# A change to a kernel

A Trainium2 kernel in Tile. Each change is traced through the code before it is run; then its result is given, and at the end why.

## The inputs

From the reference program:

~~~python
kernel_name = 'mk_decoder_preln_d1_seqx_r2_2b562a'
~~~

The reference program's inputs, by name, type and shape:

~~~text
x: float32 [2, 2048, 512]
ctx_1024: float32 [2, 128, 512]
mask_SxS2_bk0: bool [2048, 128]
L0_attn_w_fc: float32 [512, 512]
L0_attn_w_proj: float32 [512, 512]
L0_attn_ln_g: float32 [512]
L0_attn_ln_b: float32 [512]
L0_xattn_Wq: float32 [512, 1024]
L0_xattn_Wk: float32 [512, 1024]
L0_xattn_Wv: float32 [512, 1024]
L0_xattn_Wo: float32 [1024, 512]
L0_ffn_gate_w: float32 [512, 32]
L0_ffn_shared_gate_w: float32 [512, 1024]
L0_ffn_shared_up_w: float32 [512, 1024]
L0_ffn_shared_down_w: float32 [1024, 512]
L0_ffn_routed_gate_w: float32 [32, 512, 1024]
L0_ffn_routed_up_w: float32 [32, 512, 1024]
L0_ffn_routed_down_w: float32 [32, 1024, 512]
~~~

## The kernel

This version passes the check below. Parts that the changes do not touch are left out, as marked.

~~~python
import concourse.bass as bass
import concourse.tile as tile
from concourse import mybir
from contextlib import ExitStack, contextmanager
from itertools import chain, cycle
from concourse.bass import ds
F32 = mybir.dt.float32
FR = mybir.dt.float32r
BF = mybir.dt.bfloat16
I32 = mybir.dt.int32
U32 = mybir.dt.uint32
U8 = mybir.dt.uint8
A = mybir.AluOpType
AF = mybir.ActivationFunctionType
AX = mybir.AxisListType
EN = mybir.EngineType
PSUM = bass.MemoryType.PSUM
DRAM = bass.MemoryType.DRAM
T = 4096
C = 512
E = 32
FI = 1024
EPS = 1e-5
FLT_MAX = 3.4028234663852886e38
CAP = [448, 384] + [256] * 5 + [192] * 4 + [128] * 13 + [64] * 8
BLOCKS = [-(-c // 128) for c in CAP]
BASE = [sum(BLOCKS[:r]) for r in range(E)]
NB = sum(BLOCKS)
NOV = 64
NBLK = NB + NOV
PAIRS = 3
def f32(ap):
    return ap.bitcast(F32)
class Ctx:
    SLOTS = {"A": 8, "B": 8, "C": 6, "D": 6, "E": 4, "F": 8, "G": 4, "H": 3, "I": 2, "J": 2, "K": 2}
    def __init__(self, tc, stack):
        self.tc, self.nc = tc, tc.nc
        enter = stack.enter_context
        self.c = enter(tc.tile_pool(name="c", bufs=1))
        self.sm = enter(tc.tile_pool(name="sm", bufs=3))
        self.raw = enter(tc.tile_pool(name="raw", bufs=6))
        self.W = enter(tc.tile_pool(name="W", bufs=45))
        self.a = enter(tc.tile_pool(name="a", bufs=1))
        self.ps = enter(tc.tile_pool(name="ps", bufs=2, space=PSUM))
    def tile(self, tag, name, dt=F32, shape=(128, 512)):
        return self.a.tile(list(shape), dt, name=name, tag=tag, bufs=self.SLOTS[tag])
    def piece(self, name, shape=(128, 512)):
        return self.W.tile(list(shape), FR, name=name, tag="W")
    def bank(self, tag, name, shape=(128, 512)):
        return self.ps.tile(list(shape), F32, name=name, tag=tag)
    def small(self, name, n=1, dt=F32, bufs=3):
        return self.sm.tile([128, n], dt, name=name, tag=name, bufs=bufs)
    def after(self, *instructions):
        stack = ExitStack()
        for i in instructions:
            stack.enter_context(self.tc.issue_after(i.ins))
        return stack
@contextmanager
def later(g, n):
    g.tc.cur_priority += n
    yield
    g.tc.cur_priority -= n
def split(g, hi, lo, src, lo_engine=None, hi_engine=None):
    if isinstance(lo_engine, cycle):
        lo_engine = next(lo_engine)
    if hi_engine is None:
        g.nc.scalar.copy(hi, src)
    else:
        hi_engine.tensor_copy(hi, src)
    (lo_engine or g.nc.vector).tensor_tensor(lo, src, f32(hi), A.subtract)
def split_steps(g, dram, hi, lo, lo_engine=None):
    for k in range(len(hi)):
        at = 0
        for h, l in zip(hi[k], lo[k]):
            n = h.shape[-1]
            raw = g.raw.tile([128, n], F32, name="raw", tag="raw")
            g.nc.sync.dma_start(raw[:], dram[k * 128:(k + 1) * 128, at:at + n])
            split(g, h, l, raw[:], lo_engine)
            at += n
        if at > 256 or k % 2:
            yield
def weight_steps(g, dram, nk, width, name, lo_engine=None):
    hi, lo = ([[g.piece(name + z)[:] for _ in range(width // 512)] for _ in range(nk)] for z in "hl")
    yield from split_steps(g, dram, hi, lo, lo_engine)
    return hi, lo
def part(w, k, c):
    return w[k][c // 4][:, c % 4 * 128:c % 4 * 128 + 128]
def run(steps):
    try:
        while True:
            next(steps)
    except StopIteration as end:
        return end.value
def rstd(g, var, n, name):
    nc = g.nc
    ve, r0, t, r = (g.small(name + z, n) for z in ("v", "p", "t", "r"))
    nc.vector.tensor_scalar(ve[:], var, EPS, None, A.add)
    g.pow = nc.gpsimd.tensor_tensor(r0[:], ve[:], g.mhalf[:, 0:n], A.pow)
    nc.vector.scalar_tensor_tensor(t[:], r0[:], -0.5, ve[:], A.mult, A.mult)
    nc.vector.tensor_tensor(t[:], t[:], r0[:], A.mult)
    nc.vector.scalar_tensor_tensor(r[:], t[:], 1.5, r0[:], A.add, A.mult)
    return r
def ln_stats(g, xs, name):
    nc = g.nc
    n = len(xs)
    mv = g.sm.tile([128, n, 2], F32, name=name + "m", tag=name + "m")
    for i, x in enumerate(xs):
        s6 = g.small(name + "s", 6)
        nc.vector.bn_stats(s6[:], x)
        nc.vector.bn_aggr(mv[:, i, :], s6[:])
        yield
    return mv, rstd(g, mv[:, :, 1], n, name)
def normalise(g, out, x, mv, rs, i):
    return g.nc.vector.tensor_scalar(out, x, mv[:, i, 0:1], rs[:, i:i + 1], A.subtract, A.mult)
def three(terms):
    (wh, wl), (xh, xl) = terms
    return (wl, xh), (wh, xl), (wh, xh)
def context_steps(g, ctxT, wk, wv, wq, wo, kst, vst):
    nc = g.nc
    pool = nc.gpsimd
    wk2 = yield from weight_steps(g, wk, 4, 1024, "wk", pool)
    ctx = [[g.piece("ctx", (128, 2, 256)) for _ in range(2)] for _ in range(2)]
    c2 = [[c[k // 2][:, k % 2, :] for k in range(4)] for c in ctx]
    yield from split_steps(g, ctxT, *([[c] for c in cs] for cs in c2), pool)
    ks = [g.piece("ks", (128, 2, 256))[:] for _ in range(2)]
    vs = [g.piece("vs", (128, 2, 128))[:] for _ in range(2)]
    for k in ks:
        nc.gpsimd.memset(f32(k), 0.0)
    yield
    for p in range(8):
        o = g.bank("P4", "ck", (128, 256))
        n = 0
        for k in range(4):
            for w, c in three((wk2, c2)):
                nc.tensor.matmul(o[:], part(w, k, p), c[k], start=n == 0, stop=n == 11)
                n += 1
        for b in range(2):
            s = ks[b]
            for h in range(2):
                r = slice(64 * h, 64 * h + 64)
                col = slice(128 * h, 128 * h + 128)
                split(g, s[r, 0, col], s[r, 1, col], o[r, b * 128:(b + 1) * 128])
            nc.sync.dma_start(kst[b, :, p, :, :], f32(s))
        yield
    for c in range(2):
        v = yield from weight_steps(g, wv[:, c * 512:(c + 1) * 512], 4, 512, "wv", pool)
        for b in range(2):
            o = g.bank("P4", "cv")
            n = 0
            for k in range(4):
                for w, x in three((v, c2)):
                    nc.tensor.matmul(o[:], x[k][:, b * 128:(b + 1) * 128], w[k][0], start=n == 0, stop=n == 11)
                    n += 1
            for i in range(4):
                s = vs[i % 2]
                for h in range(2):
                    halves = [s[:, h, 0:64], s[:, h, 64:128]]
                    split(g, halves[h], halves[1 - h], o[:, i * 128 + 64 * h:i * 128 + 64 * h + 64])
                nc.sync.dma_start(vst[b, :, 4 * c + i, :, :], f32(s))
            yield
    g.wq2 = yield from weight_steps(g, wq, 4, 1024, "wq", pool)
    g.wo2 = yield from weight_steps(g, wo, 8, 512, "wo", pool)
def stage0(g, x, wfcT, wpT, lnT, x1, background):
    nc = g.nc
    NT = T // 512
    LAG = 7
    gb = g.c.tile([128, 2, 4], F32, name="gb")
    with later(g, 20):
        nc.sync.dma_start(gb[:], lnT)
    ys, qs = {}, {}
    def prep(t):
        rows = [slice(t * 512 + s * 128, t * 512 + s * 128 + 128) for s in range(4)]
        xt = [g.tile("G", "xt") for _ in rows]
        for v, r in zip(xt, rows):
            nc.sync.dma_start(v[:], x[r, :])
        yield
        mv = g.sm.tile([128, 4, 2], F32, name="am", tag="am")
        for i, v in enumerate(xt):
            s6 = g.small("as", 6)
            nc.vector.bn_stats(s6[:], v[:])
            nc.vector.bn_aggr(mv[:, i, :], s6[:])
            yield
        ve, r0, tt, rs, of = (g.small("a" + z, 8) for z in "vptro")
        nc.vector.tensor_scalar(ve[:, 0:4], mv[:, :, 1], EPS, None, A.add)
        nc.vector.tensor_scalar(ve[:, 4:8], mv[:, :, 1], 1.0 + EPS, EPS * EPS, A.mult, A.add)
        power = nc.gpsimd.tensor_tensor(r0[:], ve[:], g.mhalf[:], A.pow)
        nc.vector.scalar_tensor_tensor(tt[:], r0[:], -0.5, ve[:], A.mult, A.mult)
        nc.vector.tensor_tensor(tt[:], tt[:], r0[:], A.mult)
        nc.vector.scalar_tensor_tensor(rs[:], tt[:], 1.5, r0[:], A.add, A.mult)
        mean = mv[:, :, 0].unsqueeze(1).to_broadcast([128, 2, 4])
        nc.vector.scalar_tensor_tensor(of[:].rearrange("p (a n) -> p a n", a=2), mean, -1.0,
                                       rs[:].rearrange("p (a n) -> p a n", a=2), A.mult, A.mult)
        if t > 0:
            yield
        ys[t] = []
        for i, v in enumerate(xt):
            y = g.tile("C", "y")
            if t == 0 and i % 2:
                g.first = nc.vector.tensor_scalar(y[:], v[:], mv[:, i, 0:1], rs[:, 4 + i:5 + i], A.subtract, A.mult)
            else:
                nc.scalar.activation(y[:], v[:], AF.Identity, bias=of[:, 4 + i:5 + i], scale=rs[:, 4 + i:5 + i])
            ys[t].append(y)
            if i % 2:
                yield
        sc = g.small("bv", 4)
        nc.vector.tensor_scalar(sc[:], rs[:, 0:4], 1.0, None, A.add)
        for i, v in enumerate(xt):
            with g.after(power):
                nc.gpsimd.tensor_scalar(v[:], v[:], sc[:, i:i + 1], of[:, i:i + 1], A.mult, A.add)
            nc.sync.dma_start(x1[rows[i], :], v[:])
            if i % 2:
                yield
    def prep_head(t, h):
        pt = g.bank("P4", "pt")
        for s in range(4):
            nc.tensor.transpose(pt[:, s * 128:(s + 1) * 128], ys[t][s][:, h * 128:(h + 1) * 128], g.ident)
        g.q = nc.scalar.activation(pt[:], pt[:], AF.Identity, bias=gb[:, 1, h:h + 1], scale=gb[:, 0, h:h + 1])
        qh, ql = g.tile("E", "qh", FR), g.tile("F", "ql", FR)
        split(g, qh[:], ql[:], pt[:])
        qs[t, h] = (qh, ql)
    run(prep(0))
    steps = weight_steps(g, wfcT, 4, 512, "kw", cycle((nc.vector, nc.gpsimd)))
    with g.after(g.first):
        kw = run(steps)
    prep_head(0, 0)
    prep_head(0, 1)
    with g.after(g.q):
        vw = run(weight_steps(g, wpT, 4, 512, "vw"))
    prep_head(0, 2)
    prep_head(0, 3)
    P, oT, cur = {}, {}, {}
    def av(t, h, kt):
        p = P.pop((t, h, kt))
        if kt == 0:
            cur["o"] = g.bank("P3", "o")
        o = cur["o"]
        j, rb = divmod(kt, 4)
        for n, (w, y) in enumerate(three(([part(v, rb, j) for v in vw], p))):
            nc.tensor.matmul(o[:], w, y[:], start=kt == 0 and n == 0, stop=kt == 15 and n == 2)
        if kt < 15:
            return
        oT[h] = g.tile("D", "oT")
        nc.scalar.copy(oT[h][:], o[:])
        if h < 3:
            return
        for s in range(4):
            rows = x1[t * 512 + s * 128:t * 512 + s * 128 + 128, :]
            b = g.tile("IJ"[s % 2] if t < NT - 1 else "G", "b")
            nc.sync.dma_start(b[:], rows)
            pt = g.bank("P4", "pt")
            for hh in range(4):
                nc.tensor.transpose(pt[:, hh * 128:(hh + 1) * 128], oT[hh][:, s * 128:(s + 1) * 128], g.ident)
            nc.vector.tensor_tensor(b[:], pt[:], b[:], A.add)
            nc.sync.dma_start(rows, b[:])
    steps = [(t, h, kt) for t in range(NT) for h in range(4) for kt in range(16)]
    marks = []
    for i, (t, h, kt) in enumerate(steps):
        if h == 0 and kt == 2 and t + 1 < NT:
            todo = prep(t + 1)
            next(todo)
        if t + 1 < NT and (h > 0 or kt > 6) and kt % 2:
            with g.after(*marks):
                next(todo, None)
        if t > 0 and h > 0 and kt % 8 == 6:
            with g.after(*marks):
                next(background, None)
        if h > 0 and t + 1 < NT and kt == 12:
            prep_head(t + 1, h - 1)
        if h == 0 and t > 0 and kt == 8:
            prep_head(t, 3)
        s = g.bank(("P1", "P2")[kt % 2], "s")
        j, rb = divmod(kt, 4)
        for n, (w, y) in enumerate(three(([part(k, j, rb) for k in kw], qs[t, h]))):
            nc.tensor.matmul(s[:], w, y[:], start=n == 0, stop=n == 2)
        if i >= LAG:
            av(*steps[i - LAG])
        r = g.tile("K", "rl")
        m0 = nc.scalar.activation(r[:], s[:], AF.Relu)
        apart = i % 8 in (1, 3, 5, 6, 7)
        p = g.tile("H", "p") if apart else s
        m1 = nc.vector.tensor_tensor(p[:], s[:], r[:], A.mult)
        marks = [m0, m1]
        if (t, h, kt) == (NT - 1, 2, 0):
            g.marks = marks
        ph, pl = g.tile("A", "ph", FR), g.tile("B", "pl", FR)
        split(g, ph[:], pl[:], p[:], nc.gpsimd if apart else None, nc.vector if i % 8 == 2 else None)
        P[t, h, kt] = (ph, pl)
    run(background)
    for st in steps[len(steps) - LAG:]:
        av(*st)
def place(t):
    at = t // 4 * 4 + t % 2 * 2 + t % 4 // 2
    return slice(at * 256, at * 256 + 256)
def stage1(g, x1, mask, kst, vst, gate, x2, zT, zF, xs, ef, background):
    nc = g.nc
    NT = T // 256
    yT, Q, PP, PT, V, Z = {}, {}, {}, {}, {}, {}
    def transposed(rows, name, tags="BBEF", banks=("P4", "P4")):
        hi, lo = [], []
        for c in range(2):
            pt = g.bank(banks[c], "tr", (128, 2, 256))
            for k in range(2):
                for s in range(2):
                    nc.tensor.transpose(pt[:, k, s * 128:(s + 1) * 128], rows[s][:, (2 * c + k) * 128:(2 * c + k + 1) * 128], g.ident)
            hi.append(g.tile(tags[c], name + "h", FR, (128, 2, 256)))
            lo.append(g.tile(tags[2 + c], name + "l", FR, (128, 2, 256)))
            split(g, hi[c][:], lo[c][:], pt[:])
        return hi, lo
    def prep(t):
        xt = []
        for s in range(2):
            v = g.raw.tile([128, 512], F32, name="xt", tag="raw")
            nc.sync.dma_start(v[:], x1[t * 256 + s * 128:t * 256 + s * 128 + 128, :])
            xt.append(v)
        mk = g.a.tile([128, 2, 128], U8, name="mk", tag="mk", bufs=2)
        tm = t % 8
        nc.sync.dma_start(mk[:].rearrange("p a n -> p (a n)").bitcast(I32), mask[:, tm * 64:tm * 64 + 64])
        yield
        mv, rs = run(ln_stats(g, [v[:] for v in xt], "a"))
        for i, v in enumerate(xt):
            normalise(g, v[:], v[:], mv, rs, i)
        m = g.a.tile([128, 2, 128], F32, name="m", tag="m", bufs=2)
        nc.vector.tensor_scalar(m[:], mk[:], 1.0, FLT_MAX, A.subtract, A.mult)
        yield
        yT[t] = (*transposed(xt, "y", banks=("P4", "P4") if t else ("P1", "P2")), m)
    with g.after(*g.marks):
        run(prep(0))
    wq2, wo2 = g.wq2, g.wo2
    kt = [g.piece("kt", (128, 2, 256)) for _ in range(8)]
    vt = [g.piece("vt", (128, 2, 2, 128)) for _ in range(4)]
    gw = g.tile("C", "gw", FR, (128, 4, 2 * E))
    graw = g.raw.tile([128, 4, E], F32, name="graw", tag="raw")
    nc.sync.dma_start(graw[:], gate)
    split(g, gw[:, :, 0:E], gw[:, :, E:2 * E], graw[:])
    def load_k(b, q4):
        for p in (2 * q4, 2 * q4 + 1):
            nc.sync.dma_start(f32(kt[p][:]), kst[b, :, p, :, :])
    def load_v(b, q4):
        nc.sync.dma_start(f32(vt[q4][:]), vst[b, :, 2 * q4:2 * q4 + 2, :, :])
    for q4 in range(4):
        load_k(0, q4)
        load_v(0, q4)
    def queries(t, q4):
        hi, lo, m = yT[t]
        o = g.bank("P2", "q", (128, 2, 256))
        for i in range(2):
            p = 2 * q4 + i
            n = 0
            for k in range(4):
                for w, y in three((wq2, (hi, lo))):
                    nc.tensor.matmul(o[:, i, :], part(w, k, p), y[k // 2][:, k % 2, :], start=n == 0, stop=n == 11)
                    n += 1
        qh, ql = g.tile("J", "qh", FR, (128, 2, 256)), g.tile("K", "ql", FR, (128, 2, 256))
        split(g, qh[:], ql[:], o[:])
        Q[t, q4] = (qh, ql)
    def scores(t, q4):
        q2 = Q.pop((t, q4))
        m = yT[t][2]
        out = []
        for s in range(2):
            o = g.bank("P3", "sc")
            for i in range(2):
                p = 2 * q4 + i
                for n, (kk, q) in enumerate(three(((kt[p][:, 0, :], kt[p][:, 1, :]), q2))):
                    nc.tensor.matmul(o[:, i * 256:(i + 1) * 256], q[:, i, s * 128:(s + 1) * 128], kk, start=n == 0, stop=n == 2)
            e = g.tile("A", "e")
            mx, nm, su, ri = (g.small(z, 4, bufs=6) for z in ("mx", "nm", "su", "ri"))
            for h in range(4):
                hs = slice(h * 128, (h + 1) * 128)
                nc.vector.tensor_tensor_reduce(out=e[:, hs], in0=o[:, hs], in1=m[:, s, :], scale=1.0, scalar=-FLT_MAX,
                                               op0=A.add, op1=A.max, accum_out=mx[:, h:h + 1])
            with later(g, 40):
                nc.vector.tensor_scalar(nm[:], mx[:], -0.125, None, A.mult)
                for h in range(4):
                    hs = slice(h * 128, (h + 1) * 128)
                    nc.scalar.activation(e[:, hs], e[:, hs], AF.Exp, bias=nm[:, h:h + 1], scale=0.125, accum_out=su[:, h:h + 1])
                nc.vector.reciprocal(ri[:], su[:])
                e4 = e[:].rearrange("p (h n) -> p h n", h=4)
                nc.gpsimd.tensor_tensor(e4, e4, ri[:].unsqueeze(2).to_broadcast([128, 4, 128]), A.mult)
            out.append(e)
        PP[t, q4] = out
    def turn(t, q4):
        e = PP.pop((t, q4))
        PT[t, q4] = []
        for i in range(2):
            pt = g.bank("P4", "pt", (128, 2, 256))
            for h in range(2):
                for s in range(2):
                    hs = slice((2 * i + h) * 128, (2 * i + h + 1) * 128)
                    nc.tensor.transpose(pt[:, h, s * 128:(s + 1) * 128], e[s][:, hs], g.ident)
            p2 = g.tile("HB"[i], "ph", FR, (128, 2, 256)), g.tile("IA"[i], "pl", FR, (128, 2, 256))
            split(g, p2[0][:], p2[1][:], pt[:])
            PT[t, q4].append(p2)
    def values(t, q4, h):
        p2 = PT[t, q4]
        if h == 0:
            V[t, q4] = g.raw.tile([128, 2, 256], F32, name="v", tag="raw")
        v = V[t, q4]
        av = g.bank("P2", "av", (128, 2, 256))
        for i in range(2):
            for n, x_ in enumerate(p2[i][::-1]):
                nc.tensor.matmul(av[:, i, :], vt[q4][:, i, h, :], x_[:, h, :], start=n == 0, stop=n == 1)
        at, other = slice(64 * h, 64 * h + 64), slice(64 - 64 * h, 128 - 64 * h)
        nc.scalar.copy(v[at], av[other])
        nc.vector.tensor_tensor(v[at], av[at], v[at], A.add)
        if h == 0:
            return
        del PT[t, q4]
        vh, vl = g.tile("C", "vh", FR, (128, 2, 256)), g.tile("D", "vl", FR, (128, 2, 256))
        split(g, vh[:], vl[:], v[:], nc.gpsimd)
        V[t, q4] = (vh, vl)
    def outputs(t, q4):
        if q4 == 0:
            Z[t] = [g.bank("P1", "wo") for _ in range(2)]
        v2 = V.pop((t, q4))
        for s in range(2):
            for i in range(2):
                p = 2 * q4 + i
                for n, (w, y) in enumerate(three((wo2, v2))):
                    nc.tensor.matmul(Z[t][s][:], y[:, i, s * 128:(s + 1) * 128], w[p][0], start=p == 0 and n == 0, stop=p == 7 and n == 2)
    def finish(t):
        z = []
        rows = [slice(t * 256 + s * 128, t * 256 + s * 128 + 128) for s in range(2)]
        for s in range(2):
            v = g.tile("G", "xr")
            nc.sync.dma_start(v[:], x1[rows[s], :])
            z.append(v)
        yield
        for s, o in enumerate(Z.pop(t)):
            nc.vector.tensor_tensor(z[s][:], o[:], z[s][:], A.add)
            nc.sync.dma_start(x2[rows[s], :], z[s][:])
        yield
        mv, rs = run(ln_stats(g, [v[:] for v in z], "b"))
        for i, v in enumerate(z):
            if t >= NT - 2:
                z[i] = g.W.tile([128, 512], F32, name="zn", tag="W")
            normalise(g, z[i][:], v[:], mv, rs, i)
        yield
        z2 = transposed(z, "z", "BBEF" if t < NT - 2 else "JJKK")
        for i in range(2):
            for c in range(2):
                nc.sync.dma_start(zT[i, :, 2 * c:2 * c + 2, place(t)], f32(z2[i][c][:]))
        with later(g, 40):
            for c in range(2 if t > 3 else 0):
                v = g.tile("D", "zf", F32, (128, 2, 256))
                nc.gpsimd.tensor_tensor(v[:], f32(z2[0][c][:]), f32(z2[1][c][:]), A.add)
                nc.sync.dma_start(zF[:, 2 * c:2 * c + 2, place(t)], v[:])
        yield
# ... lines 449 to 454 left out
        ls = g.a.tile([2 * E, 256], F32, name="ls", tag="ls", bufs=1)
# ... lines 456 to 460 left out
        l = g.sm.tile([128, 2, E], F32, name="l", tag="l", bufs=2)
        nc.vector.tensor_copy(l[:], lg[:, :, E:2 * E])
        nc.vector.tensor_tensor(l[:], lg[:, :, 0:E], l[:], A.add)
        m8 = g.sm.tile([128, 2, 8], F32, name="m8", tag="m8")
        i8 = g.sm.tile([128, 2, 8], U32, name="i8", tag="i8")
# ... lines 466 to 473 left out
        for s in range(2):
            nc.scalar.activation(z[s][:], z[s][:], AF.Copy, scale=sg[:, s:s + 1])
            nc.sync.dma_start(xs[rows[s], :], z[s][:])
    steps = [(t, q4) for t in range(NT) for q4 in range(4)]
    pre, post = {}, {}
    def at(i):
        return steps[i] if 0 <= i < len(steps) else None
    def go(d, k, make):
        if 0 <= k < NT:
            if k not in d:
                d[k] = make(k)
            next(d[k], None)
    for _ in range(2):
        go(pre, 1, prep)
    queries(0, 0)
    for i in range(4 * NT + 12):
# ... lines 490 to 505 left out
        if i % 4 != 1:
            go(pre, (i + 2) // 4 + 1, prep)
        for after in (7, 8, 8, 9, 10, 11):
            if i >= after and (i - after) % 4 == 0:
                go(post, (i - after) // 4, finish)
        for _ in range({4 * NT - 2: 5, 4 * NT + 2: 3}.get(i, 0)):
            next(background)
    run(background)
def bc(ap, axis, n):
    k = ap.shape[-1]
    return ap.unsqueeze(axis).to_broadcast([128, n, k] if axis == 1 else [128, k, n])
def route(g, ef, tab, tri, lists, ids, plan, idx):
    nc = g.nc
    V = nc.vector
    room = []
    def small(name, dt=F32, n=E):
        if not room or room[-1][1] + n > 512:
            room.append([g.raw.tile([128, 512], F32, name="small", tag="raw"), 0])
        v, at = room[-1]
        room[-1][1] += n
        return v[:, at:at + n].bitcast(dt)
    def big(name, tag="K"):
        return g.tile(tag, "R_" + name, BF, (128, E, E))
    def table(name, a, b, op, c=None, op2=None, tag="K"):
        w = big(name, tag)
        V.tensor_tensor(w[:], a, b, op)
        if c is not None:
            V.tensor_tensor(w[:], w[:], c, op2)
        return w
    def total(out, w):
        V.tensor_reduce(out, w, AX.X, A.add)
    consts = g.a.tile([128, 256], F32, name="consts", tag="m", bufs=2)
# ... lines 538 to 540 left out
    tri32 = g.tile("K", "tri32", F32, (128, 256))
    nc.sync.dma_start(tri32[:], tri)
    trib = g.tile("K", "trib", BF, (128, 256))
    V.tensor_copy(trib[:], tri32[:])
    yield
    oh = table("oh", bc(io, 1, E), bc(ef[:], 2, E), A.is_equal, tag="J")
    run, n = oh, 1
    while n < E:
        to = big("run", "JK"[n in (1, 4, 16)])
        nc.scalar.copy(to[:, 0:n, :], run[:, 0:n, :])
        V.tensor_tensor(to[:, n:E, :], run[:, n:E, :], run[:, 0:E - n, :], A.add)
        run, n = to, 2 * n
        yield
    pos = [g.tile("G", "pos", F32, (128, 16, E)) for _ in range(2)]
    for hf in range(2):
        o = g.bank("P4", "rt", (128, 16, E))
        first = 1 - hf
        for w, x, t in ((0, oh, 0), (128, run, -1)):
            k = first if w else 0
            nc.tensor.matmul(o[:, k:, :].rearrange("p t e -> p (t e)"), trib[:, w:w + 128],
# ... lines 561 to 564 left out
    o = g.bank("P4", "rt", (128, E))
    nc.tensor.matmul(o[:], trib[:, 128:256], run[:, E - 1, :], start=True, stop=True)
    tot, key, rank = small("tot"), small("key"), small("rank")
    V.tensor_copy(tot[:], o[:])
# ... lines 569 to 603 left out
    for hf in range(2):
# ... lines 605 to 607 left out
        sel = g.tile("K", "sel", F32, (128, 16, E))
        past = g.tile("K", "past", F32, (128, 16, E))
# ... lines 610 to 637 left out
    for t in range(E):
        nc.gpsimd.indirect_dma_start(out=flat[t % 4], out_offset=bass.IndirectOffsetOnAxis(ap=dst[:, t:t + 1], axis=0),
                                     in_=toki[:, t:t + 1], in_offset=None)
        if t % 2:
            yield
    parts = []
    for v in lists:
        parts.append(g.W.tile([128, NBLK], I32, name="list", tag="W"))
# ... lines 646 to 651 left out
def shared_weights(g, wg, wu, wd):
    g.sw = {}
    for name, w in (("g", wg), ("u", wu)):
        g.sw[name] = o = [[], []]
        for k in range(4):
            if k % 2 == 0:
                pair = [g.piece("sw", (128, 2, 256)) for _ in range(2)]
            for z in range(2):
                o[z].append([g.piece("sw")[:], pair[z][:, k % 2, :]])
            yield from split_steps(g, w[k * 128:k * 128 + 128, 0:768], o[0][k:], o[1][k:])
    g.sw["d"] = yield from weight_steps(g, wd[0:768, :], 6, 512, "sd")
PRODUCTS = {1: (0, "A11", "B11"), 2: (0, "A12", "B21"), 3: (2, "S4", "B22"), 4: (1, "A22", "T4"),
            5: (2, "S1", "T1"), 6: (1, "S2", "T2"), 7: (1, "S3", "T3")}
TURN = (1, 6, 5, 7, 2, 4, 3)
INPUTS = {"A11": "EEEE", "S2": "FFFF", "S1": "FFFF", "S3": "AAAA", "A12": "AAAA", "A22": "BBBB", "S4": "BBBB"}
def sums(g, zF, G, out, engine):
# ... lines 668 to 670 left out
    for j in range(2):
        a = {}
        for half in range(2):
            for c in range(2):
                a[half, c] = v = g.W.tile([128, 512], F32, name="zs", tag="W")
# ... lines 676 to 687 left out
class Pairs:
    def __init__(self, g, sgu, wS):
        self.g, self.sgu, self.wS, self.engine = g, sgu, wS, g.nc.vector
    def raw(self, p, k):
        v = self.g.raw.tile([128, 512], F32, name="raw", tag="raw")
        self.g.nc.sync.dma_start(v[:], self.sgu[p, k])
        return v
    def put(self, v, p=None, n=None):
        g = self.g
        hi, lo = g.piece("swh"), g.piece("swl")
        split(g, hi[:], lo[:], v[:], self.engine)
        if n is not None:
            for i, x in enumerate((hi, lo)):
                g.nc.sync.dma_start(self.wS[p, n - 1, i], f32(x[:]))
        return hi, lo
    def minus(self, out, x, y):
        self.engine.tensor_tensor(out[:], x[:], y[:], A.subtract)
    def sums(self, p):
        b12, b22 = self.raw(p, 1), self.raw(p, 3)
        t3 = self.g.raw.tile([128, 512], F32, name="raw", tag="raw")
# ... lines 708 to 720 left out
        yield
    def steps(self, p, w):
        for n in TURN:
            b = PRODUCTS[n][2]
            if b[0] == "B":
                w[b] = self.put(self.raw(p, "11 12 21 22".split().index(b[1:])))
            else:
                w[b] = self.g.piece("swh"), self.g.piece("swl")
                for i in range(2):
                    self.g.nc.sync.dma_start(f32(w[b][i][:]), self.wS[p, int(b[1]) - 1, i])
            yield
def down_weights(g, wd, p, w):
    for c in range(2):
        raw = g.raw.tile([128, 512], F32, name="raw", tag="raw")
        g.nc.sync.dma_start(raw[:], wd[(2 * p + c) * 128:(2 * p + c + 1) * 128, :])
        w[c] = g.piece("dwh"), g.piece("dwl")
        split(g, w[c][0][:], w[c][1][:], raw[:], g.nc.gpsimd)
        yield
def z_tiles(g, name):
    tags = iter(INPUTS[name])
    return [[g.tile(next(tags), "z", FR) for _ in range(2)] for _ in range(2)]
def load_z(g, zT, SUM, G, name, engine):
    z = z_tiles(g, name)
    for j in range(2):
        if name[0] == "S":
            split(g, z[j][0][:], z[j][1][:], SUM[name][j][:], engine)
            continue
        at = G * 1024 + (int(name[1]) - 1) * 512
        for i in range(2):
            g.nc.sync.dma_start(f32(z[j][i][:]), zT[i, :, (int(name[2]) - 1) * 2 + j, at:at + 512])
    return z
def shared(g, zT, zF, x2, out, pairs, wd, routing, rest, rest_weights):
    nc = g.nc
    NG = T // 1024
    Z, H, ACC, SUM = {}, {}, {}, {}
    def plain_up(t, c, z):
# ... lines 757 to 765 left out
        s = g.tile("H", "s")
        nc.scalar.activation(s[:], o[0][:], AF.Silu)
        nc.vector.tensor_tensor(o[1][:], o[1][:], s[:], A.mult)
        hh, hl = g.tile("C", "hh", FR), g.tile("D", "hl", FR)
        split(g, hh[:], hl[:], o[1][:])
        H[t, c] = (hh, hl)
    def plain_down(t, s):
        o = g.bank("P1" if t == 0 and s > 1 else "P4", "d")
        for c in range(2 * PAIRS):
            for n, (w, y) in enumerate(three((g.sw["d"], H[t, c]))):
                nc.tensor.matmul(o[:], y[:, s * 128:(s + 1) * 128], w[c][0], start=c == 0 and n == 0, stop=c == 2 * PAIRS - 1 and n == 2)
        b = g.tile("I", "b")
        nc.sync.dma_start(b[:], x2[rows(0, t, s), :])
        nc.vector.tensor_tensor(b[:], o[:], b[:], A.add)
        nc.sync.dma_start(out[rows(0, t, s), :], b[:])
    def rows(G, half, s):
        at = (4 * G + s // 2 * 2 + half) * 256 + s % 2 * 128
        return slice(at, at + 128)
    def up(G, p, w, between):
# ... lines 785 to 788 left out
        def gate_or_up(x, v, s, half, c):
            if x == 0:
                nc.scalar.activation(s[:], v, AF.Silu)
                return
            engine = nc.gpsimd if (half, c) == (1, 1) else nc.vector
            engine.tensor_tensor(v, v, s[:], A.mult)
            hh, hl = g.tile("C", "hh", FR), g.tile("D", "hl", FR)
            split(g, hh[:], hl[:], v, engine)
            H[G, p, half, c] = hh, hl
        for n in TURN:
            at, a, b = PRODUCTS[n]
            for x in range(2):
# ... lines 801 to 806 left out
                if n == 1:
                    P1[x] = g.tile("G", "p1")
                    nc.scalar.copy(P1[x][:], o[:])
                elif n == 6:
                    U2[x] = g.tile("H", "u2")
                    nc.vector.tensor_tensor(U2[x][:], o[:], P1[x][:], A.add)
                elif n == 7:
                    U3[x] = g.tile("I", "u3")
# ... lines 815 to 820 left out
                elif n == 2:
                    if x == 0:
                        new.append(g.tile("H", "s"))
# ... lines 824 to 831 left out
    def down(G, p, w, half, s):
# ... lines 833 to 837 left out
        if p == 0:
            ACC[half, s] = g.W.tile([128, 512], F32, name="acc", tag="W")
# ... lines 840 to 845 left out
    parts = sums(g, zF, 1, SUM, nc.vector)
    ahead = chain(pairs.sums(0), pairs.sums(1), pairs.steps(0, w))
    for t in range(2):
        z = [[g.tile(("EF", "AB")[t][i], f"z{i}", FR) for _ in range(4)] for i in range(2)]
# ... lines 850 to 852 left out
        for c in range(2 * PAIRS):
# ... lines 854 to 857 left out
            if t == 1 or c > 1:
                next(ahead, None)
                if t == 1 and c < 3:
                    next(ahead, None)
            if t == 1:
                next(parts, None)
    for n in TURN:
        a = PRODUCTS[n][1]
        Z[a] = load_z(g, zT, SUM, 1, a, nc.vector)
        next(ahead, None)
    run(ahead)
    pairs.engine = nc.gpsimd
    steps = [(G, p) for G in range(1, NG) for p in range(PAIRS)]
    before, parts = [lambda s=s: plain_down(1, s) for s in range(4)], None
    for n, (G, p) in enumerate(steps):
        last = n + 1 == len(steps)
        if p == PAIRS - 2 and G + 1 < NG:
            parts = sums(g, zF, G + 1, SUM, nc.gpsimd)
        wn = {}
        ahead = rest_weights if last else pairs.steps(steps[n + 1][1], wn)
        behind = down_weights(g, wd, p, w)
        more = pairs.sums(2) if n == 0 else None
        def between(a):
            next(ahead, None)
            if len(before) < 5:
                next(behind, None)
            if parts:
                next(parts, None)
            if p == PAIRS - 1 and G + 1 < NG:
                Z[a] = load_z(g, zT, SUM, G + 1, a, nc.gpsimd)
            if before:
                before.pop(0)()
            if more:
                next(more, None)
            next(routing, None)
        up(G, p, w, between)
        while before:
            before.pop(0)()
        for _ in ahead:
            pass
        before = [lambda a=(G, p, w, half, s): down(*a) for half in (1, 0) for s in range(4)]
        w = wn
    run(routing)
    rest.load(0)
    while before:
        before.pop(0)()
def rest_weights(g, wg, wu, wd):
    g.rest = {}
    for name, w in (("g", wg), ("u", wu)):
        g.rest[name] = o = [[], []]
        for z in range(2):
            t = [g.piece("rw", (128, 2, 256)) for _ in range(2)]
            o[z] += [[t[k // 2][:, k % 2, :]] for k in range(4)]
        yield from split_steps(g, w[:, 256 * PAIRS:], *o)
    g.rest["d"] = yield from weight_steps(g, wd[256 * PAIRS:, :], 2, 512, "rd")
class Rest:
    def __init__(self, g, zT, out):
        self.g, self.zT, self.out = g, zT, out
        self.Z, self.S, self.H = {}, {}, {}
    def load(self, b):
        g, nc = self.g, self.g.nc
        z = []
        for c in range(2):
            z.append([])
            for i in range(2):
                v = g.tile("E", "z", FR, (128, 2, 256))
                nc.sync.dma_start(f32(v[:]), self.zT[i, :, 2 * c:2 * c + 2, place(b)])
                z[c].append(v)
        self.Z[b] = z
    def product(self, b, which, tag):
        g, nc = self.g, self.g.nc
        p = g.bank(tag, which, (128, 2, 256))
        for i in range(2):
            n = 0
            for k in range(4):
                for w, x in three((g.rest[which], self.Z[b][k // 2])):
                    nc.tensor.matmul(p[:, i, :], part(w, k, i), x[:, k % 2, :], start=n == 0, stop=n == 11)
                    n += 1
        return p
    def gate(self, b):
        g, nc = self.g, self.g.nc
        p = self.product(b, "g", "P2")
        s = g.tile("G", "s", F32, (128, 2, 256))
        nc.scalar.activation(s[:], p[:], AF.Silu)
        self.S[b] = s
    def up(self, b):
        g, nc = self.g, self.g.nc
        p = self.product(b, "u", "P3")
        s = self.S.pop(b)
        nc.vector.tensor_tensor(s[:], p[:], s[:], A.mult)
        hh, hl = g.tile("C", "hh", FR, (128, 2, 256)), g.tile("D", "hl", FR, (128, 2, 256))
        split(g, hh[:], hl[:], s[:])
        self.H[b] = hh, hl
        del self.Z[b]
    def down(self, b):
        g, nc = self.g, self.g.nc
        h = self.H.pop(b)
        for j in range(2):
# ... lines 956 to 961 left out
            v = g.tile("I", "v")
            nc.scalar.copy(v[:], o[:])
            nc.gpsimd.dma_start(self.out[b * 256 + j * 128:b * 256 + j * 128 + 128, :], v[:], accum_op=A.add)
def routed(g, xs, rest, plan, idx, wg, wu, wd, out):
    nc = g.nc
# ... lines 967 to 974 left out
    X, S, HT, W = {}, {}, {}, {}
    turns = {"u": cycle("W"), "d": cycle("A" * 8 + "B" * 8), "raw": cycle("rFrFFrFrFFrFrF")}
    def raw_tile():
        tag = next(turns["raw"])
        return g.raw.tile([128, 512], F32, name="raw", tag="raw") if tag == "r" else g.tile(tag, "raw")
    def piece(name, which):
        tag = next(turns["d" if which == "d" else "u"])
        return g.piece(name)[:] if tag == "W" else g.tile(tag, name, FR)[:]
    def load(r, which):
# ... lines 984 to 989 left out
        for n in range(8):
            k = n if width == 512 else 2 * n % 8 + n // 4
            hi[k], lo[k] = piece("rh", where), piece("rl", where)
            raw = raw_tile()
            rows, cols = (k, 0) if width == 512 else (k // 2, k % 2)
# ... lines 995 to 997 left out
    def gather(b, r, m):
        X[b] = []
        for j in range(-(-m // 128)):
            x = g.tile("H", "x")
            rows = slice(0, min(m, 128))
            nc.gpsimd.indirect_dma_start(out=x[rows], out_offset=None, in_=xs,
                                         in_offset=bass.IndirectOffsetOnAxis(ap=idx[rows, b + j:b + j + 1], axis=0))
            X[b].append(x)
    def turned(x, m, bank, tags):
        for k in range(4):
            nc.tensor.transpose(bank[:, k * m:(k + 1) * m], x[0:m, k * 128:(k + 1) * 128], g.ident[0:m, 0:m])
        hi = g.tile(tags[0], "th", FR, (128, 4, 128))
        if m == 64:
            split(g, hi[:, :, 0:64], hi[:, :, 64:128], bank[:, 0:256].rearrange("p (k n) -> p k n", k=4))
            return (hi,)
        lo = g.tile(tags[1], "tl", FR, (128, 4, 128))
        split(g, hi[:], lo[:], bank[:].rearrange("p (k n) -> p k n", k=4))
        return hi, lo
    def turn(b, r, m, tag="P1"):
# ... lines 1017 to 1021 left out
        for c in range(2):
# ... lines 1023 to 1026 left out
            hi, lo = g.tile("J", "th", FR, (128, 2, 256)), g.tile("K", "tl", FR, (128, 2, 256))
            split(g, hi[:], lo[:], pt[:])
            X[b].append((hi, lo))
    def product(p, x, w):
        n, last = 0, len(x) * (1 + len(x[0][0])) - 1
        for (xk, k), wk in zip(x, w):
            terms = three((wk, xk)) if len(xk) == 2 else [(v, xk[0]) for v in wk[::-1]]
            for v, y in terms:
                nc.tensor.matmul(p[:], y[:, k, :], v, start=n == 0, stop=n == last)
                n += 1
    def up_product(b, r, which, tag):
        hi, lo = W[r][which]
        for n in range(2):
            p = g.bank(tag, which)
            product(p, [(X[b], k) for k in range(4)], [(hi[2 * k + n], lo[2 * k + n]) for k in range(4)])
            yield p
    def both(out, p, n=0):
        at, other = slice(64 * n, 64 * n + 64), slice(64 - 64 * n, 128 - 64 * n)
        nc.scalar.copy(out[at], p[other])
        nc.vector.tensor_tensor(out[at], p[at], out[at], A.add)
    def gate(b, r, m):
        S[b] = []
        for n, p in enumerate(up_product(b, r, "g", "P2")):
            if m == 64:
                if n == 0:
                    S[b].append(g.tile("G", "s"))
                both(S[b][0], p, n)
            else:
                s = g.tile("G", "s")
# ... lines 1056 to 1059 left out
    def up(b, r, m):
        if m == 64:
            u = g.tile("D", "u")
            for n, p in enumerate(up_product(b, r, "u", "P3")):
                both(u, p, n)
            s = S[b][0]
            nc.vector.tensor_tensor(s[:], u[:], s[:], A.mult)
            return
        for s, p in zip(S[b], up_product(b, r, "u", "P3")):
            nc.vector.tensor_tensor(s[:], p[:], s[:], A.mult)
    def hidden(b, r, part):
        if part == 0:
            HT[b] = []
        for q in (2 * part, 2 * part + 1):
            o = []
            for which, tag in (("g", "P2"), ("u", "P3")):
                p = g.bank(tag, which, (128, 2, 256))
                for i in range(2):
                    cols = slice((2 * q + i) % 4 * 128, (2 * q + i) % 4 * 128 + 128)
                    n = 0
                    for k in range(4):
                        piece = 2 * k + q // 2
                        for w, x in three((W[r][which], X[b][k // 2])):
                            nc.tensor.matmul(p[:, i, :], w[piece][:, cols], x[:, k % 2, :], start=n == 0, stop=n == 11)
                            n += 1
                o.append(p)
            s = g.tile("G", "s", F32, (128, 2, 256))
            nc.scalar.activation(s[:], o[0][:], AF.Silu)
            nc.vector.tensor_tensor(s[:], o[1][:], s[:], A.mult)
            hh, hl = g.tile("C", "hh", FR, (128, 2, 256)), g.tile("D", "hl", FR, (128, 2, 256))
            split(g, hh[:], hl[:], s[:])
            HT[b].append((hh, hl))
    def turn_h(b, r, m):
        if m == 64:
# ... lines 1094 to 1098 left out
            for n in range(2):
                h = g.tile("C", "th", FR, (128, 4, 128))
# ... lines 1101 to 1104 left out
    def down(b, r, m):
        h = HT.pop(b)
        hi, lo = W[r]["d"]
        for j in range(-(-m // 128)):
# ... lines 1109 to 1117 left out
            v = g.tile("I", "v")
# ... lines 1119 to 1122 left out
            rows = slice(0, min(m, 128))
            nc.gpsimd.indirect_dma_start(out=out, out_offset=bass.IndirectOffsetOnAxis(ap=idx[rows, b + j:b + j + 1], axis=0),
                                         in_=v[rows], in_offset=None, bounds_check=T - 1, oob_is_err=False, compute_op=A.add)
    left = [(b, None, 256) for b in range(T // 256)]
    blocks = [left.pop(0)]
    for r in order:
        at = 0
        while at < CAP[r]:
            m = next(m for m in (256, 128, 64) if at + m <= CAP[r])
            blocks.append((BASE[r] + at // 128, r, m))
            at += m
# ... lines 1134 to 1137 left out
    def prepare(b, r, m):
        if r is None:
            if b > 0:
                rest.load(b)
        else:
            gather(b, r, m)
    def first(b, r, m):
        if r is None:
            rest.gate(b)
        elif m < 256:
            gate(b, r, m)
        else:
            hidden(b, r, 0)
    def second(b, r, m):
        if r is None:
            rest.up(b)
        elif m < 256:
            up(b, r, m)
        else:
            hidden(b, r, 1)
    def third(b, r, m):
        if r is None:
            rest.down(b)
        else:
            down(b, r, m)
    def turn_x(b, r, m, *tag):
        if r is not None:
            turn(b, r, m, *tag)
    def turn_hidden(b, r, m):
        if r is not None:
            turn_h(b, r, m)
    with later(g, -200):
        prepare(*blocks[0])
        prepare(*blocks[1])
# ... lines 1172 to 1196 left out
def overflow(g, xs, plan, ids, wg, wu, wd, out):
    nc, tc = g.nc, g.tc
    with tc.tile_pool(name="a4", bufs=1) as a, tc.tile_pool(name="ps4", bufs=1, space=PSUM) as ps:
        n = nc.values_load(plan[0:1, 96:97], min_val=0, max_val=NOV)
        with tc.For_i(0, n, 1) as i:
            e = nc.values_load(plan[0:1, ds(i + 32, 1)], engines=[EN.SP], min_val=0, max_val=E - 1)
            ix = a.tile([128, 1], I32, name="ix")
            nc.sync.dma_start(ix[:], ids[:, ds(i + NB, 1)])
            w = []
            for src, nk, width in ((wg, 4, 1024), (wu, 4, 1024), (wd, 8, 512)):
                v = a.tile([128, nk, width], F32, name=f"w{len(w)}")
                nc.sync.dma_start(v[:], src[ds(e, 1), :, :].rearrange("o (k p) d -> p (o k) d", p=128))
                w.append(v)
            x = a.tile([128, C], F32, name="x")
            nc.gpsimd.indirect_dma_start(out=x[:], out_offset=None, in_=xs,
                                         in_offset=bass.IndirectOffsetOnAxis(ap=ix[:, 0:1], axis=0))
            pt = ps.tile([128, 512], F32, name="pt")
            for k in range(4):
                nc.tensor.transpose(pt[:, k * 128:(k + 1) * 128], x[:, k * 128:(k + 1) * 128], g.ident)
            xT = a.tile([128, 512], F32, name="xT")
            nc.vector.tensor_copy(xT[:], pt[:])
            h = a.tile([128, 2, 512], F32, name="h")
            for c in range(2):
                o = []
                for j in range(2):
                    p = ps.tile([128, 512], F32, name=f"p{j}{c}")
# ... lines 1223 to 1227 left out
            ht = a.tile([128, 2, 512], F32, name="ht")
            for c in range(2):
                p = ps.tile([128, 512], F32, name=f"q{c}")
# ... lines 1231 to 1233 left out
            p = ps.tile([128, 512], F32, name="dn")
            for k in range(8):
                nc.tensor.matmul(p[:], ht[:, k // 4, (k % 4) * 128:(k % 4 + 1) * 128], w[2][:, k, :], start=k == 0, stop=k == 7)
            v = a.tile([128, 512], F32, name="v")
            nc.scalar.copy(v[:], p[:])
            nc.gpsimd.indirect_dma_start(out=out, out_offset=bass.IndirectOffsetOnAxis(ap=ix[:, 0:1], axis=0),
                                         in_=v[:], in_offset=None, bounds_check=T - 1, oob_is_err=False, compute_op=A.add)
def constants():
    import numpy as np
    tab = np.zeros((128, 160), np.float32)
    tab[:, 0:64] = np.arange(64)
    tab[:, 64:96] = BASE
    tab[:, 96:128] = CAP
    tab[:, 128:160] = np.arange(32)[None, :] * 128 + np.arange(128)[:, None]
    tri = np.ones((128, 256), np.float32)
    tri[:, 0:128] = np.triu(np.ones((128, 128), np.float32), 1)
    return {"tab": tab, "tri": tri, "ident": np.eye(128, dtype=np.float32)}
def build(tc, I, out):
    from contextlib import ExitStack
    nc = tc.nc
    with ExitStack() as outer:
        const = outer.enter_context(tc.tile_pool(name="k", bufs=1))
        d = outer.enter_context(tc.tile_pool(name="dr", bufs=1, space=DRAM))
        ident = const.tile([128, 128], F32, name="ident")
        plan = const.tile([128, 97], I32, name="plan")
        kst = d.tile([2, 128, 8, 2, 256], F32, name="kst")
        vst = d.tile([2, 128, 8, 2, 128], F32, name="vst")
        x1 = d.tile([T, C], F32, name="x1")
        x2 = d.tile([T, C], F32, name="x2")
        zT = d.tile([2, 128, 4, T], F32, name="zT")
        zF = d.tile([128, 4, T], F32, name="zF")
        wS = d.tile([PAIRS, 4, 2, 128, 512], F32, name="wS")
        xs = d.tile([T + 1, C], F32, name="xs")
        ids = d.tile([128, NBLK], I32, name="ids")
        lists = [d.tile([128, NBLK], I32, name=f"list{n}") for n in range(4)]
        with ExitStack() as inner:
            g = Ctx(tc, inner)
            g.ident = ident[:]
            g.mhalf = g.c.tile([128, 8], F32, name="mhalf")
            nc.gpsimd.memset(g.mhalf[:], -0.5)
            ef = g.c.tile([128, E], F32, name="ef")
            idx = g.c.tile([128, NB], I32, name="idx")
            with later(g, 20):
                nc.sync.dma_start(ident[:], I["ident"])
                empty = g.tile("A", "empty", I32, (128, NBLK))
                nc.gpsimd.memset(empty[:], T)
                for v in lists:
                    nc.sync.dma_start(v[:], empty[:])
            stage0(g, I["x"], I["wfcT"], I["wpT"], I["lnT"], x1,
                   context_steps(g, I["ctxT"], I["wk"], I["wv"], I["wq"], I["wo"], kst, vst))
            zero = g.c.tile([128, 4], F32, name="zero")
            nc.gpsimd.memset(zero[:], 0.0)
            nc.sync.dma_start(xs[T:T + 1, :].rearrange("o (p k) -> (o p) k", p=128), zero[:])
            stage1(g, x1, I["mask"], kst, vst, I["gate"], x2, zT, zF, xs, ef, shared_weights(g, I["sg"], I["su"], I["sd"]))
# ... lines 1288 to 1293 left out
def kernel(x, ctx_1024, mask_SxS2_bk0, L0_attn_w_fc, L0_attn_w_proj, L0_attn_ln_g, L0_attn_ln_b, L0_xattn_Wq, L0_xattn_Wk,
# ... lines 1295 to 1299 left out
    def arr(a):
        return np.ascontiguousarray(a)
    gu = np.stack([np.asarray(w)[:, :256 * PAIRS].reshape(2, 2, 128, PAIRS, 2, 128)
                   for w in (L0_ffn_shared_gate_w, L0_ffn_shared_up_w)])
    arrays = {
        "x": arr(np.asarray(x).reshape(T, C)),
        "ctxT": arr(np.asarray(ctx_1024).reshape(256, C).T),
        "mask": arr(np.asarray(mask_SxS2_bk0).view(np.uint8).reshape(16, 128, 128).transpose(1, 0, 2)).reshape(128, 2048).view(np.int32),
        "wfcT": arr(np.asarray(L0_attn_w_fc).T),
        "wpT": arr(np.asarray(L0_attn_w_proj).T),
        "lnT": arr(np.stack([np.asarray(L0_attn_ln_g).reshape(4, 128).T, np.asarray(L0_attn_ln_b).reshape(4, 128).T], 1)),
        "wq": arr(L0_xattn_Wq), "wk": arr(L0_xattn_Wk), "wv": arr(L0_xattn_Wv), "wo": arr(L0_xattn_Wo),
# ... lines 1312 to 1318 left out
    I = {k: nc.dram_tensor(f"in_{k}", a.shape, mybir.dt.from_np(a.dtype), kind="ExternalInput").ap() for k, a in arrays.items()}
    out = nc.dram_tensor("out_0_dram", (T, C), F32, kind="ExternalOutput").ap()
    with tile.TileContext(nc, schedule_with_timeline_sim=True) as tc:
        build(tc, I, out)
    r = run_bass_kernel_spmd(nc, [{f"in_{k}": a for k, a in arrays.items()}], core_ids=[0])
    return r.results[0]["out_0_dram"].reshape(2, 2048, C)
~~~

## The check

Each version is built for the chip and then run in the instruction-level simulator with its race detector on. The run must end, and the outputs must be finite and agree with the reference within bounds. A version can fail by a data race, a semaphore race, a deadlock, NaN or inf, wrong values, a read of memory that it has not written, or a refusal by the build. The simulator fills memory that was never written with NaN and refuses most reads of bytes that still belong to an earlier tile. Tile gives a tile its slot at its first write; tiles of one tag take their slots in the order in which the code first writes them, while other ready work may be reordered; a deadlock over slots is found when the kernel is built.

## Change 1, to the kernel above

~~~diff
--- before.py
+++ after.py
@@ -219,15 +219,12 @@
         split(g, qh[:], ql[:], pt[:])
         qs[t, h] = (qh, ql)
     run(prep(0))
-    steps = weight_steps(g, wfcT, 4, 512, "kw", cycle((nc.vector, nc.gpsimd)))
+    kw, vw = ([[[g.piece(n + z)[:]] for _ in range(4)] for z in "hl"] for n in ("kw", "vw"))
+    keys, vals = split_steps(g, wfcT, *kw, cycle((nc.vector, nc.gpsimd))), split_steps(g, wpT, *vw)
     with g.after(g.first):
-        kw = run(steps)
+        next(keys)
     prep_head(0, 0)
-    prep_head(0, 1)
-    with g.after(g.q):
-        vw = run(weight_steps(g, wpT, 4, 512, "vw"))
-    prep_head(0, 2)
-    prep_head(0, 3)
+    begin = {1: keys, 2: vals, 3: vals, 4: keys, 5: vals, 6: vals, 8: keys, 9: 1, 11: 2, 14: 3}
     P, oT, cur = {}, {}, {}
     def av(t, h, kt):
         p = P.pop((t, h, kt))
@@ -255,6 +252,12 @@
     steps = [(t, h, kt) for t in range(NT) for h in range(4) for kt in range(16)]
     marks = []
     for i, (t, h, kt) in enumerate(steps):
+        if i in begin:
+            if isinstance(begin[i], int):
+                prep_head(0, begin[i])
+            else:
+                with g.after(*marks):
+                    next(begin[i])
         if h == 0 and kt == 2 and t + 1 < NT:
             todo = prep(t + 1)
             next(todo)
~~~

### Trace

1. The diff, in order.
 - Hunk 1a drops the two up-front `weight_steps` runs. It builds 16 `g.piece` tiles (tag "W") as `kw` and `vw`, and makes two `split_steps` generators, `keys` and `vals`.
 - Hunk 1b advances `keys` once under `g.after(g.first)`, keeps `prep_head(0, 0)`, and removes the other three heads together with `g.after(g.q)`.
 - Hunk 1c adds the dictionary `begin`.
 - Hunk 2 makes steps named in `begin` run either `prep_head(0, n)` (tags E, F, bank P4) or one `next` under `g.after(*marks)` (tags raw, W).

2. Shape of `kw`. The outer expression yields, per name, `[[[piece] x 4] for z in "hl"]`, so `kw[0][k]` is a one-element list holding an AP of [128, 512] FR. `weight_steps` with `width // 512` = 1 returned the same structure as a tuple. `*kw` fills `hi, lo`, and the cycle lands in `lo_engine`. `part(w, k, c)` takes `w[k][c // 4]` with c in 0..3, so index 0. The two-way unpacking `kw, vw = (...)` draws exactly two items. Structure and types agree with all readers.

3. How many times may each generator be advanced? In `split_steps`, `at` is 512 after one piece, so `if at > 256 or k % 2` is true at every k and there are four yields. `keys` is advanced before the loop and at i = 1, 4, 8, which makes four. `vals` is advanced at i = 2, 3, 5, 6, also four. A fifth `next` would raise StopIteration, and none is made. All four k of each are traced, because the body for k runs before its yield. The closing statement of each generator holds no work.

4. Are key pieces written before they are read? The score matmul at step i of t = 0, h = 0 uses `j, rb = divmod(kt, 4)` and `part(k, j, rb)`, so it reads row block j = kt // 4.
 - i = 0..3 read block 0, traced before the loop.
 - i = 4..7 read block 1, traced at i = 1.
 - i = 8..11 read block 2, traced at i = 4.
 - i = 12..15 read block 3, traced at i = 8.

 The `begin` code stands at the top of the body, ahead of the matmul. Every write precedes its first read in trace order, so Tile records a true dependency.

5. The value pieces are indexed the other way: `part(v, rb, j)` reads row block rb = kt % 4. `av` first runs at i = LAG = 7 with kt = 0 (block 0), then i = 8 block 1, i = 9 block 2, i = 10 block 3. The writes are at i = 2, 3, 5, 6. The tightest gap is block 0 to 3 all complete by i = 6, one step before the first `av`. This closes with `if i >= LAG`.

6. Queries. `qs[0, 0]` is made before the loop and read at i = 0..15. `qs[0, 1]` is made at i = 9 and first read at i = 16. `qs[0, 2]` is made at i = 11 and read from 32; `qs[0, 3]` at i = 14 and read from 48. No KeyError arises and no read runs ahead of its write. The other loop call, `prep_head(t + 1, h - 1)`, first fires at h = 1, kt = 12, i = 28, so the order of heads stays 0,0 to 0,3, then 1,0.

7. Slots of tag C (6), since the `y` tiles of t = 0 now live longer. `prep(1)` starts at i = 2 and advances at odd kt > 6: i = 7, 9, 11, 13 for the four statistics, and i = 15 for the rstd part up to the `t > 0` yield. It writes y0, y1 at i = 17 and y2, y3 at i = 19. Four slots hold `ys[0]`; y0 and y1 take the last two. Then y2 needs a release of `ys[0][0]`, whose last reader is now the transpose of `prep_head(0, 3)` at i = 14. Since 14 < 19, the release lies behind readers already traced, and no cycle forms.

8. Slots of E (4) and F (8). The four heads of t = 0 fill E. The fifth `qh` at i = 28 waits for `qs[0, 0]`, last read at i = 15. F has room beyond that. Both are unaffected by the later creation of heads 1 to 3.

9. PSUM. `prep_head` takes P4 with two buffers at i = 9, 11, 14. Scores use P1 and P2, and `o` uses P3, so no bank is held across by a consumer that itself waits for P4. The other P4 user in stage 0's body, the final block of `av`, first runs for h = 3, kt = 15, far later. Background work needs t > 0. Each `pt` is released by its own `split`.

10. Tags W and raw. The W first writes now go kwh0, kwl0, kwh1, kwl1, vwh0 and so on, but there are still 16 of 45 before the background begins at t = 1, so none waits for a slot. Each `raw` tile is released by its own two split instructions, so six slots cannot jam.

11. Could the NoSync edges close a cycle? `marks` at i is the Relu and multiply of step i - 1. At i = 1 they exist, because step 0 set them. The splits at i = 4 (block 2) follow step 3, which needs block 0. The splits at i = 8 (block 3) follow step 7, which needs block 1. The vals splits at i = 6 follow step 5 and feed `av` at i = 10. Every edge points to earlier work that never needs the gated piece. The GpSimd halves from the cycle get no such edge and keep only data dependencies.

12. Operands. Split instructions are unchanged: ScalarE copy, VectorE or GpSimd subtract on SBUF. GpSimd is handed only `raw` and W tiles, not PSUM; `prep_head` uses the default VectorE for its PSUM source. `g.q` loses its printed reader but is still assigned. `g.first` is set inside `run(prep(0))` at t = 0, i = 1, before its use.

13. Weighing. The arithmetic is the same and only moved. The riskiest new access is the `av` read of value block 0 at i = 7, closed by `vals` at i = 2 together with `if i >= LAG`. Next comes the C slot reuse at i = 19, closed by `14: 3` in `begin`. No fault is found in the printed lines, and the left-out lines do not bear on stage 0. The forecast is that the version will pass.

Verdict before the run: it passes the check (chance of passing: 93 in 100).

### Result

The version passed the check.

## Why change 1 passed

A near version read memory that it had not written, or went out of bounds:

~~~text
RuntimeError: Attempt to read data for sbuf tensor vwl_172 (id: 47) accessed memory that's uninitialized
~~~

From that version to this one:

~~~diff
--- before.py
+++ after.py
@@ -225,5 +225,5 @@
         next(keys)
     prep_head(0, 0)
-    begin = {1: keys, 2: vals, 3: keys, 5: vals, 6: keys, 8: 1, 9: vals, 11: 2, 12: vals, 14: 3}
+    begin = {1: keys, 2: vals, 3: vals, 4: keys, 5: vals, 6: vals, 8: keys, 9: 1, 11: 2, 14: 3}
     P, oT, cur = {}, {}, {}
     def av(t, h, kt):
~~~

All sixteen pieces of `kw` and `vw` now exist from the start, so a piece can be named in a matmul before any code has written it. Apart from key block 0, which the `next(keys)` before the loop writes, only the keys of `begin` decide when each row block is written. Value blocks are the easiest to miss: `part(v, rb, j)` with `j, rb = divmod(kt, 4)` takes a new block every trip, so `av` needs blocks 0, 1, 2, 3 at i = 7, 8, 9, 10 (LAG = 7).

This version advances `vals` at i = 2, 3, 5, 6, so all four blocks are written before i = 7.

The near version advanced it at 2, 5, 9, 12. Block 2 was written at the top of trip 9, just in time, but block 3 was written at 12 and read at 10. The message names a `vwl` tile, and `three` issues `(wl, xh)` first, so the low half is the first one touched. By these trips block 3 is the only value block read before its write; the message itself gives no block.

Keys held in both: block 3 was written at 6 there and at 8 here, and is first read at 12.

The rule is in the code (trace order of write and read) and in the message.

The trace in hindsight. The forecast was right. Step 5 decided it, by setting the writes at i = 2, 3, 5, 6 against the reads at 7 to 10.

Two statements are false. Step 5: "The tightest gap is block 0 to 3 all complete by i = 6, one step before the first `av`". Per block the gaps are 5, 5, 4 and 4 trips, so blocks 2 and 3 are tightest. Step 13: "The riskiest new access is the `av` read of value block 0 at i = 7". The closing it names does hold for block 0, but the near version has it too and still failed; the risk lay in block 3, which the entry at 6 closes.

Two more are incomplete. Step 6 speaks of "The other loop call", but there is also `prep_head(t, 3)`, which first fires at i = 72 and keeps the order. Step 12 sets `g.first` at i = 1, but `i % 2` holds at i = 3 as well, so the instruction in use is the one from i = 3.

The counts of steps 3, 4, 6, 7 and 11 recount correctly. The pass settles the doubts on C slots and ordering edges; the chip was not run. No step rested on a left-out line.

To carry over. When up-front loading becomes loading on a trip schedule, list for every block the trip that writes it and the trip that first reads it, using the consumer's own index order and lag. Here keys advance every four trips but values every trip, so the last value block needs its own check.
